# A change to a kernel

A Trainium2 kernel in raw Bass. Each change is traced through the code before it is run; then its result is given, and at the end why.

## The inputs

From the reference program:

~~~python
kernel_name = 'mk_seq_postln_d1_jaxref_r4_ce3286'
_drawn_inputs = setup_inputs
def setup_inputs(seed: int=0):
    np.random.seed(seed)
    _w = jnp.asarray
    def _L0_attn_setup():
        import jax, jax.numpy as jnp
        import numpy as np
        NUM_HEADS = 16
        ENCODER_DIM = 256
        HEAD_DIM = ENCODER_DIM // NUM_HEADS
        BATCH, SEQ_LEN = (2, 512)
        def alibi_slopes(num_heads):
            x = (2.0 ** 8) ** (1.0 / num_heads)
            return jnp.asarray([1.0 / x ** (i + 1) for i in range(num_heads)], dtype=jnp.float32)
        key = jax.random.key(seed)
        ks = jax.random.split(key, 9)
        d = ENCODER_DIM
        s = 0.02
        return {'inputs': jax.random.normal(ks[0], (BATCH, SEQ_LEN, d), dtype=jnp.float32), 'Wq': jax.random.normal(ks[1], (d, d), dtype=jnp.float32) * s, 'bq': jax.random.normal(ks[2], (d,), dtype=jnp.float32) * s, 'Wk': jax.random.normal(ks[3], (d, d), dtype=jnp.float32) * s, 'bk': jax.random.normal(ks[4], (d,), dtype=jnp.float32) * s, 'Wv': jax.random.normal(ks[5], (d, d), dtype=jnp.float32) * s, 'bv': jax.random.normal(ks[6], (d,), dtype=jnp.float32) * s, 'Wo': jax.random.normal(ks[7], (d, d), dtype=jnp.float32) * s, 'bo': jax.random.normal(ks[8], (d,), dtype=jnp.float32) * s}
    _L0_attn_in = _L0_attn_setup()
    def _L0_ffn_setup():
        import jax, jax.numpy as jnp
        import numpy as np
        E = 8
        key = jax.random.key(seed)
        k0, k1, k2, k3 = jax.random.split(key, 4)
        B, S, H, F = (4, 1024, 256, 1024)
        x = jax.random.normal(k0, (B, S, H), jnp.float32)
        Wr = jax.random.normal(k1, (E, H), jnp.float32) * 0.02
        W1 = jax.random.normal(k2, (E, H, F), jnp.float32) * 0.02
        b1 = jnp.zeros((E, F), jnp.float32)
        W2 = jax.random.normal(k3, (E, F, H), jnp.float32) * 0.02
        b2 = jnp.zeros((E, H), jnp.float32)
        return {'x': x, 'Wr': Wr, 'W1': W1, 'b1': b1, 'W2': W2, 'b2': b2}
    _L0_ffn_in = _L0_ffn_setup()
    _d = {'L0_attn_inputs': _L0_attn_in['inputs'], 'L0_attn_Wq': _L0_attn_in['Wq'], 'L0_attn_bq': _L0_attn_in['bq'], 'L0_attn_Wk': _L0_attn_in['Wk'], 'L0_attn_bk': _L0_attn_in['bk'], 'L0_attn_Wv': _L0_attn_in['Wv'], 'L0_attn_bv': _L0_attn_in['bv'], 'L0_attn_Wo': _L0_attn_in['Wo'], 'L0_attn_bo': _L0_attn_in['bo'], 'L0_ffn_Wr': _L0_ffn_in['Wr'], 'L0_ffn_W1': _L0_ffn_in['W1'], 'L0_ffn_b1': _L0_ffn_in['b1'], 'L0_ffn_W2': _L0_ffn_in['W2'], 'L0_ffn_b2': _L0_ffn_in['b2']}
    _x0 = _d['L0_attn_inputs']
    _d['L0_attn_inputs'] = jax.random.normal(jax.random.fold_in(jax.random.key(seed), 1), (16, 512, 256), dtype=_x0.dtype)
    del _x0
    return _d
def setup_inputs(seed=0):
    import zlib
    import numpy as np
    out = dict(_drawn_inputs(seed))
    spreads = {'L0_ffn_b1': (0.0, 0.8), 'L0_ffn_b2': (0.0, 0.601)}
    factors = {'L0_attn_Wq': 8.0,
     'L0_attn_bq': 35.298,
     'L0_attn_Wk': 8.0,
     'L0_attn_bk': 64.0,
     'L0_attn_bv': 8.0,
     'L0_attn_bo': 2.939,
     'L0_ffn_Wr': 8.0,
     'L0_ffn_W1': 3.968,
     'L0_ffn_W2': 3.695}
    for name, (base, spread) in spreads.items():
        noise = np.random.default_rng([zlib.crc32(name.encode()), seed]).standard_normal(out[name].shape)
        drawn = base * np.exp(spread * noise) if base else spread * noise
        out[name] = jnp.asarray(drawn.astype(out[name].dtype))
    for name, factor in factors.items():
        out[name] = (out[name] * factor).astype(out[name].dtype)
    return out
~~~

## The kernel

This version passes the check below. Parts that the changes do not touch are left out, as marked.

~~~python
from contextlib import ExitStack
import concourse.bass as bass
from concourse import mybir
F32 = mybir.dt.float32
F32R = mybir.dt.float32r
ALU = mybir.AluOpType
ACT = mybir.ActivationFunctionType
AX_X = mybir.AxisListType.X
P = 128
BATCH, SEQ, DIM = 16, 512, 256
HEADS, HEAD_DIM = 16, 16
TILES = SEQ // P
CH = DIM // P
GROUPS = HEADS // 4
EXPERTS, HIDDEN = 8, 1024
HC = HIDDEN // P
EPS = 1e-5
QSCALE = HEAD_DIM ** -0.5
HALF = 64
PAIRS = HEADS // 2
Q_HIGH, Q_LOW = (0, 2), (2, 1)
K_HIGH, K_LOW = (1, 2), (0, 1)
ROW_BIAS = 3 * HEAD_DIM
ROW_MAX = ROW_BIAS + 2
ROWS_MAX = ROW_MAX
ROWS_EXP = ROW_MAX + 2
LOADS = 12 * 16
M_LOADS = 4 * 16
STEPS = 64
MAX_FROM = 20
USES = ((7, "v", 0), (15, "v", 1), (19, "wo", 0), (23, "nm", 1), (31, "proj", 0),
        (35, "wo", 1), (43, "proj", 1), (51, "proj", 2), (55, "nm", 0), (63, "proj", 3),
        (3, "wr", 0), (7, "yt", 0), (11, "yt", 1))
IN_PARTS = ("proj", "v")
PART = 4
HIGH_AT = {19: 0, 27: 1}
LOW_AT = {22: 0, 27: 1}
STATS_AT = {33: 0, 49: 1}
KEEP_AT = 3
MOMENTS_AT = {41: 0, 57: 1}
NORM_AT = {1: 0, 9: 1}
INVERT_AT = 17
CTX_HIGH_AT = (59, 11)
KEPT = 2
MOVES = 5 * 16
SUMS = 64
SECOND_AT = {20: (2, 0), 22: (2, 1), 24: (3, 0), 26: (3, 1)}
SECOND_READ_AT = {52: 2, 54: 3}
PRESENT = {"proj": (0, 13), "v": (0, 14), ("nm", 0): (-1, 14), ("nm", 1): (0, 15),
           "wo": (2, 17), "wr": (15, 15), "yt": (15, 15)}
FIRST, LAST = -1, BATCH - 1
PRODUCTS_AT = {u: (i // CH, i % CH) for i, u in enumerate((27, 31, 39, 43, 47, 51, 55, 59))}
ASIDE = {(-1, 3): ("wo", 0, BATCH), (-1, 4): ("wo", 1, BATCH), (0, 4): ("wo", 0, BATCH + 1), (0, 5): ("wo", 1, BATCH + 1)}
READ_BEHIND = {(-1, 3): (-1, -1), (-1, 4): (-1, 2)}
SPLIT_WEIGHTS_AT = {13: 0, 16: 1, 37: 2, 41: 3}
SECOND_BEHIND = ((2,), (), (3,), (4,), (), (5,), (), (6, 7))
EPILOGUE_BEHIND = (3, 5, 7)
def within(s, lo, hi):
    return lo <= s <= hi
def uses_of(s):
    if s >= BATCH:
        return [(0, kind, i) for kind, i, at in ASIDE.values() if at == s]
    return [(u, kind, i) for u, kind, i in sorted(USES) if within(s, *PRESENT[(kind, i) if kind == "nm" else kind])]
def used(s, kind, i):
    order = [(k, j) for _, k, j in uses_of(s)]
    here = order.index((kind, i)) + 1
    return sum(len(uses_of(r)) for r in range(FIRST, s)) + here
def max_at(s, u):
    a, n = (s + 1, (u - MAX_FROM) // 2) if u >= MAX_FROM else (s, (u + STEPS - MAX_FROM) // 2)
    return [(a, n)] if u % 2 == 0 and within(a, 0, BATCH - 1) else []
class Linear:
    def __init__(self, pair, step, start):
        self.pair, self.step, self.start = pair, step, start
    def __add__(self, n):
        return Linear(self.pair, self.step, self.start + n)
    def __sub__(self, n):
        return self + -n
    def __mul__(self, n):
        return Linear(self.pair, self.step * n, self.start * n)
def count(x):
    return x.pair * x.step + x.start if isinstance(x, Linear) else x
def wait(eng, semaphore, x):
    if isinstance(x, Linear) or x > 0:
        eng.wait_ge(semaphore, count(x))
def layers(nc, io, y1, out, q_parts_dram, k_parts_dram, rows_dram, inv_dram):
    with ExitStack() as ctx:
        offsets = {}
        def sb(name, shape, dt=F32):
            offsets[name] = -(-nc.sbuf_base // 32) * 32
            return ctx.enter_context(nc.sbuf_tensor(name, shape, dt))
        def ps(name, shape):
            return ctx.enter_context(nc.psum_tensor(name, shape, F32))
        def sem(name):
            return ctx.enter_context(nc.semaphore(name))
# ... lines 95 to 100 left out
        xt = sb("xt", [P, CH, SEQ])
        xt_hi = sb("xt_hi", [P, CH, SEQ], F32R)
        xt_lo = sb("xt_lo", [P, CH, SEQ], F32R)
        parts = [sb(f"{n}_parts", [P, 2, CH, SEQ], F32R) for n in "qk"]
# ... lines 105 to 116 left out
        x_res = sb("x_res", [P, TILES, DIM])
# ... lines 118 to 127 left out
        def over(name, shape, tensor, dt=F32):
            return nc.alloc_sbuf_tensor_at(name, shape, dt, offset=offsets[tensor])
# ... lines 130 to 204 left out
        vo_lo = sem("vo_lo")
        first_full = sem("first_full")
        first_read = sem("first_read")
        first_values = sem("first_values")
        second_full = sem("second_full")
        second_read = sem("second_read")
        first_landed = [sem(f"first_landed{i}") for i in range(2)]
        cleared = sem("cleared")
        bv_wide = sem("bv_wide")
        bo_full = sem("bo_full")
        bo_ready = sem("bo_ready")
        x_in = sem("x_in")
        xres_in = sem("xres_in")
        xres_ready = sem("xres_ready")
        side_full = sem("side_full")
        side_read = sem("side_read")
        xt_high = sem("xt_high")
        xt_low = sem("xt_low")
        part_high = sem("part_high")
# ... lines 224 to 231 left out
        saved = [[sem(f"{n}{f}_saved") for f in range(CH)] for n in "qk"]
# ... lines 233 to 249 left out
        xt_view = io["inputs_turned"].rearrange("b (c p) s -> b p c s", p=P)
# ... lines 251 to 253 left out
        w1_view = io["L0_ffn_W1"][last_expert].rearrange("(c p) f -> p c f", p=P)
        w2_view = io["L0_ffn_W2"][last_expert].rearrange("(c p) n -> p c n", p=P)
        weights = [io[f"L0_attn_W{n}"].rearrange("(c p) n -> p c n", p=P) for n in "qkvo"]
        w_raw = [ctx_rows[:, i // 2, i % 2, :].rearrange("p (c n) -> p c n", c=CH) for i in range(4)]
        bv_cols = inv_wide[:, 0, 0:DIM].rearrange("p (c m) -> p c m", c=CH)
        ps_second = [ps_side, ps_pv, ps_exp[0], ps_exp[1]]
        block = ctx.enter_context(nc.Block())
        def landed_by(f, a):
            return a * LOADS + (LOADS if f else 0)
        def slots(eng, slot):
            for s in range(FIRST, LAST + 1):
                slot(s, s % 2)
        def f_slots(eng, f_slot):
            f_slot(-1, 1, True, False)
            f_slot(0, 0, True, True)
            with eng.Fori(0, (BATCH - 2) // 2) as pair:
                f_slot(Linear(pair, 2, 1), 1, True, True)
                f_slot(Linear(pair, 2, 2), 0, True, True)
            f_slot(BATCH - 1, 1, False, True)
        def asides(s, i):
            return [ASIDE[(s, i)]] if isinstance(s, int) and (s, i) in ASIDE else []
        def reads_behind(s, i):
            if not isinstance(s, int):
                return []
            return [use for at, use in ASIDE.items() if READ_BEHIND.get(at, at) == (s, i)]
        def has_a(s):
            return within(s, -1, BATCH - 3)
        def has_e(s):
            return within(s, 0, BATCH - 1)
        def has_w(s):
            return within(s, 1, BATCH)
        def has_o(s):
            return within(s, 2, BATCH + 1)
        def uses_at(s, u):
            return [(kind, i) for at, kind, i in uses_of(s) if at == u]
        def load_stack(eng, k, a, e, f, columns=range(PAIRS // CH), signal=None):
            dram, stack, blocks = ((q_parts_dram, qs, (Q_HIGH, Q_LOW)), (k_parts_dram, ks, (K_HIGH, K_LOW)))[k]
            eng.wait_ge(saved[k][f], a * 32 + 32)
            c, cs = 4 * f + columns[0], len(columns)
            for part in range(2):
                first, times = blocks[part]
                for odd in range(2):
                    for again in range(times):
                        row = HALF * odd + (first + again) * HEAD_DIM
                        eng.dma_start(stack[e][row:row + HEAD_DIM, c:c + cs, :].bitcast(F32),
                                      dram[part, 2 * c:2 * c + 2 * cs].rearrange("(c t) r n -> t r c n", t=2)[odd]
                                      ).then_inc(landed[f] if signal is None else signal, 16)
        @block.sync
        def _(sync):
            sync.dma_start(rows_dram, io["rows"]).then_inc(rows_in, 16)
            sync.dma_start(w_raw[0], weights[0]).then_inc(weight_in[0], 16)
            sync.dma_start(xt[:], xt_view[0]).then_inc(x_in, 16)
            sync.dma_start(w_raw[1], weights[1]).then_inc(weight_in[1], 16)
            for i, n in enumerate("qk"):
                for c in range(CH):
                    sync.dma_start(b_qk[:, i, c:c + 1], io[f"L0_attn_b{n}"][c * P:(c + 1) * P].rearrange("(p a) -> p a", a=1)).then_inc(const_in, 16)
            sync.dma_start(w_raw[2], weights[2]).then_inc(weight_in[2], 16)
            sync.dma_start(w_raw[3], weights[3]).then_inc(weight_in[3], 16)
            for c in range(CH):
                sync.dma_start(bv[:, c:c + 1], io["L0_attn_bv"][c * P:(c + 1) * P].rearrange("(p a) -> p a", a=1)).then_inc(bias_in, 16)
            sync.dma_start(bo[:], io["L0_attn_bo"].partition_broadcast(P)).then_inc(bias_in, 16)
            sync.dma_start(ident[:], io["identity"]).then_inc(ident_in, 16)
            def bias_rows(i):
                for odd in range(2):
                    row = HALF * odd + ROW_BIAS
                    sync.dma_start(qs[i][row:row + 2].bitcast(F32), rows_dram[2:4, odd]).then_inc(rows_set[i], 16)
                    sync.dma_start(ks[i][row:row + 4].bitcast(F32), rows_dram[:, odd]).then_inc(rows_set[i], 16)
            def save(a, f, k):
                if a == 1 and f == 0:
                    for pair in range(2):
                        sync.wait_ge(first_landed[pair], LOADS)
                wait(sync, landed[f], landed_by(f, a - 1))
                for dram in ((q_parts_dram, k_parts_dram)[k],):
                    for part in range(2):
                        if part == 0:
                            sync.wait_ge(part_high, a * 4 + 2 * f + k + 1)
                        elif a == 0:
                            sync.wait_ge(first_read, 2 * f + k + 1)
                        elif a == 1:
                            sync.wait_ge(second_read, 2 * f + k + 1)
                        else:
                            sync.wait_ge(side_read, used(a - 2, "proj", 2 * f + k))
                        sync.dma_start(dram[part, 8 * f:8 * f + 8], parts[k][:, part, f, :].bitcast(F32)).then_inc(saved[k][f], 16)
            def load(a, e, f, columns=range(PAIRS // CH), signal=None, which=(0, 1)):
                for k in which:
                    load_stack(sync, k, a, e, f, columns, signal)
            def maxima(s, e, f):
                sync.wait_ge(side_read, used(s, "nm", f))
                for odd in range(2):
                    for part in range(2):
                        row = HALF * odd + ROW_MAX + part
                        sync.dma_start(qs[e][row:row + 1, 4 * f:4 * f + 4, :].bitcast(F32),
                                       m_parts[f][4 * odd:4 * odd + 4, part:part + 1, :].bitcast(F32)).then_inc(m_landed[f], 16)
            def keep(w):
                sync.wait_ge(ln_done, w * 2 + 2)
                sync.dma_start(y_view[w], normed[:]).then_inc(y_saved, 16)
            def move(b, g):
                sync.wait_ge(ctx_kept, b * GROUPS + g + 1)
                wait(sync, ct_low, 2 * (b - 1))
                for j in range(4):
                    row = (4 * g + j) * HEAD_DIM % P
                    sync.dma_start(ctx_rows[row:row + HEAD_DIM, b % 2, g // 2, :],
                                   ctx_t[32 * j:32 * j + HEAD_DIM, g % KEPT, :]).then_inc(ctx_moved[g % KEPT], 16)
                sync.dma_start(sums[b % 2][32 * g:32 * g + 32, :],
                               ctx_t[HEAD_DIM:P:32, g % KEPT, :].rearrange("j (a n) -> j a n", n=SUMS)).then_inc(ctx_moved[g % KEPT], 16)
            def store_reciprocals(b):
                wait(sync, inv_landed, b * 32)
                sync.wait_ge(inv_done, b + 1)
                sync.dma_start(inv_dram.rearrange("h (a n) -> (h a) n", n=SUMS), sums[b % 2][:]).then_inc(inv_saved, 16)
            def widen(b):
                wait(sync, ctx_scaled, b)
                sync.wait_ge(inv_saved, b * 16 + 16)
                for c in range(CH):
                    sync.dma_start(inv_wide[:, c, :], inv_dram[8 * c:8 * c + 8].rearrange("h (a n) -> h a n", a=1).to_broadcast([8, HEAD_DIM, SEQ])
                                   ).then_inc(inv_landed, 16)
            def load_feed_forward():
                sync.dma_start(w1_raw[:], w1_view).then_inc(w1_in, 16)
                sync.dma_start(w2_raw[:], w2_view).then_inc(w2_in, 16)
                sync.dma_start(wr_raw[:], io["L0_ffn_Wr"]).then_inc(f_const_in, 16)
                sync.dma_start(b1_raw[:], io["L0_ffn_b1"][last_expert].rearrange("(c p) -> c p", p=P)).then_inc(f_const_in, 16)
                sync.dma_start(b2[:], io["L0_ffn_b2"][last_expert].partition_broadcast(P)).then_inc(b2_in, 16)
            def load_first_rows():
                sync.wait_ge(y_saved, 16 * 2)
                sync.wait_ge(xt_low, 2 * BATCH)
                sync.dma_start(y_turn[0][:], y_view[0]).then_inc(y_turn_in[0], 16)
                sync.dma_start(y_turn[1][:], y_view[1]).then_inc(y_turn_in[1], 16)
                sync.dma_start(y_res[0][:], y_view[0]).then_inc(y_res_in[0], 16)
                sync.dma_start(y_res[1][:], y_view[1]).then_inc(y_res_in[1], 16)
            def slot(s, e):
# ... lines 383 to 399 left out
                if has_a(s):
                    sync.wait_ge(xt_low, s * 2 + 6)
                    if s + 3 < BATCH:
                        sync.dma_start(xt[:], xt_view[s + 3]).then_inc(x_in, 16)
                if has_w(s):
                    widen(s - 1)
                if has_a(s):
                    save(s + 2, 0, 0)
                if has_e(s):
                    move(s, 1)
                if s == BATCH - 2:
                    load_feed_forward()
                if has_w(s):
                    if has_o(s):
                        sync.wait_ge(side_read, used(s, "wo", 1))
                    sync.dma_start(x_res[:], x_view[s - 1]).then_inc(xres_in, 16)
                if has_a(s):
                    save(s + 2, 0, 1)
                    wait(sync, exp_full, s * STEPS + STEPS // 2)
                    load(s + 2, e, 0)
                if has_e(s):
                    move(s, 2)
                if has_a(s):
                    save(s + 2, 1, 0)
                if within(s, -1, BATCH - 2):
                    maxima(s, 1 - e, 0)
                if s == BATCH - 2:
                    load_first_rows()
            sync.wait_ge(rows_in, 16)
            bias_rows(0)
            sync.wait_ge(xt_low, 2)
            sync.dma_start(xt[:], xt_view[1]).then_inc(x_in, 16)
            save(0, 0, 0)
            save(0, 0, 1)
            load(0, 0, 0, (0, 1), first_landed[0], which=(0,))
            sync.wait_ge(first_landed[0], LOADS)
            load(0, 0, 0, (2, 3), first_landed[1], which=(0,))
            save(0, 1, 0)
            save(0, 1, 1)
            load(0, 0, 1, which=(0,))
            bias_rows(1)
            slots(sync, slot)
            def f_slot(s, e, has_n, has_f):
                if isinstance(s, int) and s < 0:
                    return
                if has_n:
# ... lines 446 to 462 left out
            sync.wait_ge(side_read, used(BATCH, "wo", 1))
            sync.dma_start(x_res[:], x_view[BATCH - 1]).then_inc(xres_in, 16)
            def f_store(w):
                sync.wait_ge(f_ln_done, count(w + 1))
                sync.dma_start(out_view[count(w)], f_normed[:]).then_inc(out_saved, 16)
            def f_store_last():
                for t in range(TILES):
                    sync.wait_ge(f_ln_done, BATCH + t)
                    sync.dma_start(out_view[BATCH - 1][:, t, :], f_normed[:, t, :]).then_inc(out_saved, 16)
# ... lines 472 to 475 left out
        def _(pe):
            def three_products(out, pairs):
                n = len(pairs)
                for i, (l_hi, l_lo, r_hi, r_lo) in enumerate(pairs):
                    nc.tensor.matmul(out, l_hi, r_hi, start=i == 0, stop=False)
                    nc.tensor.matmul(out, l_hi, r_lo, start=False, stop=False)
                    last = nc.tensor.matmul(out, l_lo, r_hi, start=False, stop=i == n - 1)
                return last
            def scores_for_exp(b, e, u):
                tick, j = u // 4, u % 4
                head, kt = 4 * (tick // 4) + j, tick % 4
                c, low = head // 2, HALF * (head % 2)
                if u % (STEPS // 2) == 0:
                    pe.wait_ge(m_landed[u // (STEPS // 2)], b * M_LOADS + M_LOADS)
                wait(pe, exp_done, b * STEPS + u - 1)
                nc.tensor.matmul(ps_exp[u % 2][:], ks[e][low:low + ROWS_EXP, c, kt * P:(kt + 1) * P],
                                 qs[e][low:low + ROWS_EXP, c, :], start=True, stop=True).then_inc(exp_full, 1)
            def probs_times_values(b, e, tick):
                g, kt = tick // 4, tick % 4
                if kt == 0:
                    wait(pe, ctx_kept, b * GROUPS + g)
                pe.wait_ge(exp_done, b * STEPS + 4 * tick + 4)
                for j in range(4):
                    last = nc.tensor.matmul(ps_pv[32 * j:32 * j + 32, :], vals[e][:, kt, 4 * g + j, :],
                                            probs[:, 4 * (tick % 2) + j, :], start=kt == 0, stop=kt == 3)
                last.then_inc(pv_done, 1)
            def scores_for_max(a, e, n):
                c, qt = n // TILES, n % TILES
                if a == 0 and n in (0, 8):
                    pe.wait_ge(first_landed[n // 8], LOADS)
                elif n % 16 == 0:
                    pe.wait_ge(landed[n // 16], landed_by(n // 16, a))
# ... lines 508 to 517 left out
            def second_projection(i, c):
                if i == 0:
                    pe.wait_ge(xt_low, 3 + c)
                if (i, c) == (1, 0):
                    pe.wait_ge(bo_ready, 1)
                if (i, c) == (2, 0):
                    pe.wait_ge(first_values, 2)
                k, f = i % 2, i // 2
                at = slice(f * P, (f + 1) * P)
                out = ps_second[i][:]
                nc.tensor.matmul(out, w_hi[:, k, c, at], xt_hi[:, c], start=c == 0, stop=False)
                nc.tensor.matmul(out, w_hi[:, k, c, at], xt_lo[:, c], start=False, stop=False)
                last = nc.tensor.matmul(out, w_lo[:, k, c, at], xt_hi[:, c], start=False, stop=c == CH - 1)
                if c == CH - 1:
                    last.then_inc(second_full, 1)
# ... lines 533 to 588 left out
            def values_bias():
                pe.wait_ge(bv_wide, CH)
                pe.wait_ge(weight_in[3], 16)
                for c in range(CH):
                    last = nc.tensor.matmul(ps_pv[:, 0:DIM], bv_cols[:, c], w_raw[3][:, c], start=c == 0, stop=c == CH - 1)
                last.then_inc(bo_full, 1)
# ... lines 595 to 621 left out
            def turn_rows(n, e, c):
                if c == 0:
                    pe.wait_ge(y_turn_in[1 - e], count(n * 8 + (16 - 8 * (1 - e))))
                wait(pe, t_read, n * 2 + c - 3)
                for t in range(TILES):
                    last = nc.tensor.transpose(ps_t[c][:, t * P:(t + 1) * P], y_turn[1 - e][:, t, c * P:(c + 1) * P], ident[:])
                last.then_inc(t_full, 1)
# ... lines 629 to 711 left out
        def _(act):
            def exponential(b, e, u):
                tick = u // 4
                if u % 4 == 0:
                    wait(act, pv_done, b * 16 + tick - 1)
                act.wait_ge(exp_full, b * STEPS + u + 1)
                nc.scalar.activation(probs[:, u % 8, :], ps_exp[u % 2][:], ACT.Exp).then_inc(exp_done, 1)
            def keep_context(b, s, g):
                act.wait_ge(pv_done, b * 16 + 4 * g + 4)
                wait(act, ctx_moved[g % KEPT], (b * GROUPS + g) // KEPT * MOVES)
                nc.scalar.activation(ctx_t[:, g % KEPT, :], ps_pv[:], ACT.Copy).then_inc(ctx_kept, 1)
            def context_high(i, w):
                act.wait_ge(ctx_scaled, w + 1)
                if w > 0:
                    act.wait_ge(side_full, used(w + 1, "wo", 1))
                nc.scalar.activation(ct_hi[:, i], ctx_rows[:, w % 2, i], ACT.Copy).then_inc(ct_high, 1)
            def input_high(i, b):
                if i == 0:
                    act.wait_ge(x_in, b * 16 + 16)
                    if b > 0:
                        act.wait_ge(side_full, used(b - 2, "v", 1))
                nc.scalar.activation(xt_hi[:, i], xt[:, i], ACT.Copy).then_inc(xt_high, 1)
            def first_projection(i):
                k, f = i % 2, i // 2
                act.wait_ge(first_full, i + 1)
                nc.scalar.activation(parts[k][:, 0, f, :], ps_max[f][:, k, :], ACT.Identity,
                                     bias=b_qk[:, k, f:f + 1]).then_inc(part_high, 1)
            def second_projection(i):
                k, f = i % 2, i // 2
                act.wait_ge(second_full, i + 1)
                act.wait_ge(saved[k][f], 32)
                nc.scalar.activation(parts[k][:, 0, f, :], ps_second[i][:], ACT.Identity,
                                     bias=b_qk[:, k, f:f + 1]).then_inc(part_high, 1)
            def first_value(i):
                act.wait_ge(first_full, 4 + i + 1)
                nc.scalar.activation(vals[0][:, 2 * i:2 * i + 2, :, 0:HEAD_DIM],
                                     ps_exp[i][:].rearrange("p (t h d) -> p t h d", t=2, h=HEADS), ACT.Copy).then_inc(first_values, 1)
            def weight_high(i):
                act.wait_ge(weight_in[i], 16)
                nc.scalar.activation(w_hi[:, i], w_raw[i], ACT.Copy).then_inc(vo_hi, 1)
            def read(kind, i, s, e):
                act.wait_ge(side_full, used(s, kind, i))
                if kind == "proj":
                    k, f = i % 2, i // 2
                    wait(act, saved[k][f], s * 32 + 64)
                    nc.scalar.activation(parts[k][:, 0, f, :], ps_side[:], ACT.Identity,
                                         bias=b_qk[:, k, f:f + 1]).then_inc(part_high, 1)
                if kind == "v":
                    if i == 0:
# ... lines 761 to 765 left out
                if kind == "nm":
                    wait(act, m_landed[i], (s if i else s + 1) * M_LOADS)
                    nc.scalar.activation(m_parts[i][:, 0, :], ps_side[0:8, :], ACT.Copy, scale=-1.0).then_inc(nm_high, 1)
            def slot(s, e):
# ... lines 770 to 788 left out
            input_high(1, 0)
            weight_high(2)
            act.wait_ge(const_in, 16 * 4)
            act.wait_ge(weight_hi, 3)
            for i in range(4):
                first_projection(i)
            load_stack(act, 1, 0, 0, 0, (0, 1), first_landed[0])
            act.wait_ge(cleared, 4)
            first_value(0)
            first_value(1)
            second_projection(0)
            second_projection(1)
            load_stack(act, 1, 0, 0, 0, (2, 3), first_landed[1])
            weight_high(3)
            load_stack(act, 1, 0, 0, 1)
            second_projection(2)
            second_projection(3)
            slots(act, slot)
            keep_context(BATCH - 1, BATCH, GROUPS - 1)
            act.wait_ge(side_read, used(BATCH - 1, "wr", 0))
# ... lines 809 to 829 left out
        def _(dve):
# ... lines 831 to 835 left out
            def weight(i):
                scale = QSCALE if i == 0 else 1.0
                dve.wait_ge(weight_in[i], 16)
                nc.vector.tensor_scalar(w_hi[:, i], w_raw[i], scale, None, ALU.mult).then_inc(weight_hi, 1)
                dve.wait_ge(weight_hi, i + 1)
                nc.vector.scalar_tensor_tensor(out=w_lo[:, i], in0=w_raw[i], scalar=scale, in1=w_hi[:, i].bitcast(F32),
                                               op0=ALU.mult, op1=ALU.subtract).then_inc(weight_lo, 1)
            def first_projection(i):
                k, f = i % 2, i // 2
                dve.wait_ge(part_high, i + 1)
                nc.vector.scalar_tensor_tensor(out=parts[k][:, 1, f, :], in0=ps_max[f][:, k, :], scalar=b_qk[:, k, f:f + 1],
                                               in1=parts[k][:, 0, f, :].bitcast(F32), op0=ALU.add, op1=ALU.subtract).then_inc(first_read, 1)
            def row_max(a, n):
                c, qt = n // TILES, n % TILES
                dve.wait_ge(max_full, a * 32 + n + 1)
                nc.vector.tensor_reduce(mx[:, c // 4, qt, :].rearrange("p (o c) -> p o c", o=2)[:, :, c % 4:c % 4 + 1],
                                        ps_max[n % 2][:], AX_X, ALU.max).then_inc(max_read, 1)
            def read(kind, i, s, e):
                if kind == "proj":
                    k, f = i % 2, i // 2
                    dve.wait_ge(part_high, s * 4 + 8 + i + 1)
                    nc.vector.scalar_tensor_tensor(out=parts[k][:, 1, f, :], in0=ps_side[:], scalar=b_qk[:, k, f:f + 1],
                                                   in1=parts[k][:, 0, f, :].bitcast(F32), op0=ALU.add, op1=ALU.subtract).then_inc(side_read, 1)
                if kind == "wr":
                    dve.wait_ge(side_full, used(s, kind, i))
# ... lines 861 to 863 left out
                    dve.wait_ge(wr_high, 1)
                    nc.vector.tensor_tensor(wr[:, :, 1], turned, wr[:, :, 0].bitcast(F32), ALU.subtract).then_inc(side_read, 1)
                if kind == "yt":
                    dve.wait_ge(yt_high, i + 1)
                    nc.vector.tensor_tensor(yt_lo[:, i], ps_side[:], yt_hi[:, i].bitcast(F32), ALU.subtract).then_inc(side_read, 1)
                if kind == "wo":
                    dve.wait_ge(side_full, used(s, kind, i))
# ... lines 871 to 873 left out
                    nc.vector.tensor_tensor(res[:, 2 * i:2 * i + 2, :], ps_side[:].rearrange("p (t d) -> p t d", t=2),
                                            x_res[:, 2 * i:2 * i + 2, :], ALU.add).then_inc(side_read, 1)
                if kind == "nm":
                    b = s if i else s + 1
                    dve.wait_ge(nm_high, s * 2 + 1 + (1 if i else 2))
                    nc.vector.scalar_tensor_tensor(out=m_parts[i][:, 1, :], in0=ps_side[0:8, :], scalar=-1.0, in1=m_parts[i][:, 0, :].bitcast(F32),
                                                   op0=ALU.mult, op1=ALU.subtract).then_inc(side_read, 1)
            def invert(w):
                for r in range(KEPT):
                    dve.wait_ge(ctx_moved[r], (w + 1) * GROUPS // KEPT * MOVES)
                nc.vector.reciprocal(sums[w % 2][:], sums[w % 2][:]).then_inc(inv_done, 1)
            def split_weight(step):
# ... lines 886 to 889 left out
                if step == 1:
                    dve.wait_ge(w1_high, 1)
                    nc.vector.tensor_tensor(w1_lo, w1_raw[:], w1_hi.bitcast(F32), ALU.subtract).then_inc(w1_low, 1)
                if step == 2:
                    dve.wait_ge(w2_in, 16)
                    nc.vector.tensor_copy(w2_hi, w2_raw[:]).then_inc(w2_high, 1)
                if step == 3:
                    dve.wait_ge(w2_high, 1)
                    nc.vector.tensor_tensor(w2_lo, w2_raw[:], w2_hi.bitcast(F32), ALU.subtract).then_inc(w2_low, 1)
            def input_low(i, b):
                dve.wait_ge(xt_high, b * 2 + i + 1)
                nc.vector.tensor_tensor(xt_lo[:, i], xt[:, i], xt_hi[:, i].bitcast(F32), ALU.subtract).then_inc(xt_low, 1)
            def statistics(i, s):
                dve.wait_ge(side_read, used(s, "wo", i))
                for t in (2 * i, 2 * i + 1):
                    nc.vector.bn_stats(stats[:, t, :], res[:, t, :]).then_inc(ln_stats, 1)
            def means(i, w):
                for t in (2 * i, 2 * i + 1):
                    dve.wait_ge(ln_stats, w * TILES + t + 1)
                    dve.sem_inc(dve_through)
                    nc.vector.bn_aggr(moments[:, t, :], stats[:, t, :]).then_inc(ln_moments, 1)
            def normalise(i, w):
                if i == 0:
                    dve.wait_ge(ln_rstd, w * 2 + 2)
                    wait(dve, y_saved, w * 16)
                for t in (2 * i, 2 * i + 1):
                    last = nc.vector.tensor_scalar(normed[:, t, :], res[:, t, :], moments[:, t, 0:1], rstd[:, t:t + 1],
                                                   ALU.subtract, ALU.mult)
                last.then_inc(ln_done, 1)
# ... lines 919 to 943 left out
            dve.wait_ge(const_in, 16 * 4)
            nc.vector.tensor_scalar(b_qk[:, 0], b_qk[:, 0], QSCALE, None, ALU.mult).then_inc(weight_hi, 1)
            dve.wait_ge(weight_hi, 3)
            for i in range(4):
                first_projection(i)
            def second_projection(i):
                k, f = i % 2, i // 2
                dve.wait_ge(part_high, 4 + i + 1)
                nc.vector.scalar_tensor_tensor(out=parts[k][:, 1, f, :], in0=ps_second[i][:], scalar=b_qk[:, k, f:f + 1],
                                               in1=parts[k][:, 0, f, :].bitcast(F32), op0=ALU.add, op1=ALU.subtract).then_inc(second_read, 1)
            dve.wait_ge(bias_in, 16 * 3)
            for c in range(CH):
                nc.vector.tensor_copy(bv_cols[:, c], bv[:, c:c + 1].to_broadcast([P, P])).then_inc(bv_wide, 1)
            dve.wait_ge(x_in, 16 * 2)
            dve.wait_ge(first_full, 6)
            for i in range(CH):
                nc.vector.tensor_copy(xt_hi[:, i], xt[:, i]).then_inc(xt_high, 1)
                input_low(i, 1)
            dve.wait_ge(bo_full, 1)
            nc.vector.tensor_tensor(bo[:], ps_pv[:, 0:DIM], bo[:], ALU.add).then_inc(bo_ready, 1)
            second_projection(0)
            second_projection(1)
            slots(dve, slot)
            def column(x):
                return x.rearrange("p (t a) -> p t a", a=1)
            def epilogue(s, e, t):
                dve.wait_ge(f2_full, count(s * TILES + t + 1))
                if isinstance(s, int) and s == 0 and t == 0:
# ... lines 972 to 984 left out
            def f_normalise(w):
                if isinstance(w, int) and w < 0:
                    return
                wait(dve, out_saved, w * 16)
                for t in range(TILES):
                    last = nc.vector.tensor_scalar(f_normed[:, t, :], f_res[:, t, :], f_moments[:, t, 0:1], f_rstd[:, t:t + 1],
                                                   ALU.subtract, ALU.mult)
                last.then_inc(f_ln_done, 1)
            def f_normalise_last(t):
                dve.wait_ge(f_ln_rstd, (BATCH - 1 + t) * 2 + 2)
                if t == 0:
                    dve.wait_ge(out_saved, (BATCH - 1) * 16)
                nc.vector.tensor_scalar(f_normed[:, t, :], f_res[:, t, :], f_moments[:, t, 0:1], f_rstd[:, t:t + 1],
                                        ALU.subtract, ALU.mult).then_inc(f_ln_done, 1)
            def gates(s, e):
                dve.wait_ge(r_exp, count(s + 1))
                nc.vector.tensor_reduce(column(total[:]), expd[:], AX_X, ALU.add).then_inc(r_step, 1)
                dve.wait_ge(r_step, count(s * 6 + 4))
                nc.vector.reciprocal(f_inv[:], total[:]).then_inc(r_step, 1)
                dve.wait_ge(r_step, count(s * 6 + 5))
                nc.vector.tensor_tensor(column(gate[e][:]), expd[:, :, last_expert:EXPERTS], column(f_inv[:]),
                                        ALU.mult).then_inc(r_step, 1)
                dve.wait_ge(r_step, count(s * 6 + 6))
            def f_slot(s, e, has_n, has_f):
# ... lines 1009 to 1011 left out
                if has_n and not begin:
                    for c in range(CH):
                        dve.wait_ge(t_high, count(n * 2 + c - 1))
                        nc.vector.tensor_tensor(yt_lo[:, c], ps_t[c][:], yt_hi[:, c].bitcast(F32), ALU.subtract).then_inc(t_read, 1)
                if begin:
                    normalise(0, BATCH - 3)
# ... lines 1018 to 1082 left out
            def add_bias(w):
                pool.wait_ge(xres_in, w * 16 + 16)
                nc.gpsimd.tensor_tensor(x_res[:], x_res[:], bo[:].rearrange("p (a d) -> p a d", a=1).to_broadcast([P, TILES, DIM]),
                                        ALU.add).then_inc(xres_ready, 1)
            def deviations(w):
                pool.wait_ge(ln_moments, w * TILES + TILES)
                pool.sem_inc(pool_through)
                nc.gpsimd.tensor_scalar(rstd[:].rearrange("p (t a) -> p t a", a=1), moments[:, :, 1:2], EPS, None, ALU.add).then_inc(ln_rstd, 1)
                pool.wait_ge(ln_rstd, w * 2 + 1)
                nc.gpsimd.tensor_tensor(rstd[:], rstd[:], power[:], ALU.pow).then_inc(ln_rstd, 1)
            def scale(w):
                pool.wait_ge(inv_landed, w * 32 + 32)
                nc.gpsimd.tensor_tensor(ctx_rows[:, w % 2], ctx_rows[:, w % 2], inv_wide[:], ALU.mult).then_inc(ctx_scaled, 1)
            def context_low(i, w):
                pool.wait_ge(ct_high, w * 2 + i + 1)
                nc.gpsimd.tensor_tensor(ct_lo[:, i], ctx_rows[:, w % 2, i], ct_hi[:, i].bitcast(F32), ALU.subtract).then_inc(ct_low, 1)
            def slot(s, e):
                if has_w(s - 1):
                    context_low(1, s - 2)
                if has_w(s):
                    scale(s - 1)
                    add_bias(s - 1)
                if has_o(s):
                    deviations(s - 2)
                if has_w(s):
                    context_low(0, s - 1)
                if s == LAST:
                    context_low(1, s - 1)
# ... lines 1111 to 1140 left out
def build(nc, io, out):
    y1 = nc.dram_tensor("attn_out", [BATCH, SEQ, DIM], F32, kind="Internal").ap()
    q_parts = nc.dram_tensor("q_parts_dram", [2, HEADS, HEAD_DIM, SEQ], F32, kind="Internal").ap()
    k_parts = nc.dram_tensor("k_parts_dram", [2, HEADS, HEAD_DIM, SEQ], F32, kind="Internal").ap()
    rows = nc.dram_tensor("rows_dram", [4, 2, PAIRS, SEQ], F32, kind="Internal").ap()
    inv = nc.dram_tensor("inv_dram", [HEADS, SEQ], F32, kind="Internal").ap()
    layers(nc, io, y1, out, q_parts, k_parts, rows, inv)
_INS = ['L0_attn_inputs', 'L0_attn_Wq', 'L0_attn_bq', 'L0_attn_Wk', 'L0_attn_bk', 'L0_attn_Wv', 'L0_attn_bv',
        'L0_attn_Wo', 'L0_attn_bo', 'L0_ffn_Wr', 'L0_ffn_W1', 'L0_ffn_b1', 'L0_ffn_W2', 'L0_ffn_b2']
def constants():
    import numpy as np
    base = (2.0 ** 8) ** (1.0 / HEADS)
    slopes = np.asarray([1.0 / base ** (i + 1) for i in range(HEADS)], np.float32)
    bias = slopes[:, None] * np.arange(SEQ, dtype=np.float32)[None, :]
    upper = bias.view(np.uint32) & np.uint32(0xFFFFF000)
    ones = np.ones_like(bias)
    parts = np.stack([upper.view(np.float32), bias - upper.view(np.float32), ones, ones])
    rows = np.ascontiguousarray(parts.reshape(4, PAIRS, 2, SEQ).transpose(0, 2, 1, 3))
    return {"identity": np.eye(P, dtype=np.float32), "rows": rows}
def kernel(**inputs):
# ... lines 1161 to 1167 left out
    for name, a in [(n, inputs[n]) for n in _INS] + [("inputs_turned", turned)] + list(constants().items()):
        a = np.ascontiguousarray(a)
        arrays[f"in_{name}"] = a
        io[name] = nc.dram_tensor(f"in_{name}", a.shape, mybir.dt.from_np(a.dtype), kind="ExternalInput").ap()
    out = nc.dram_tensor("out", (BATCH, SEQ, DIM), F32, kind="ExternalOutput").ap()
# ... lines 1173 to 1176 left out
~~~

## The check

Each version is built for the chip and then run in the instruction-level simulator with its race detector on. The run must end, and the outputs must be finite and agree with the reference within bounds. A version can fail by a data race, a semaphore race, a deadlock, NaN or inf, wrong values, a read of memory that it has not written, or a refusal by the build. The simulator fills memory that was never written with NaN and refuses most reads of bytes that still belong to an earlier tile.

## Change 1, to the kernel above

~~~diff
--- before.py
+++ after.py
@@ -31,6 +31,7 @@
 USES = ((7, "v", 0), (15, "v", 1), (19, "wo", 0), (23, "nm", 1), (31, "proj", 0),
         (35, "wo", 1), (43, "proj", 1), (51, "proj", 2), (55, "nm", 0), (63, "proj", 3),
         (3, "wr", 0), (7, "yt", 0), (11, "yt", 1))
+FIRST_TURN = 51
 IN_PARTS = ("proj", "v")
 PART = 4
 HIGH_AT = {19: 0, 27: 1}
@@ -44,8 +45,8 @@
 KEPT = 2
 MOVES = 5 * 16
 SUMS = 64
-SECOND_AT = {20: (2, 0), 22: (2, 1), 24: (3, 0), 26: (3, 1)}
-SECOND_READ_AT = {52: 2, 54: 3}
+SECOND_AT = {24: (2, 0), 28: (2, 1), 32: (3, 0), 36: (3, 1)}
+SECOND_READ_AT = {26: 0, 28: 1, 52: 2, 54: 3}
 PRESENT = {"proj": (0, 13), "v": (0, 14), ("nm", 0): (-1, 14), ("nm", 1): (0, 15),
            "wo": (2, 17), "wr": (15, 15), "yt": (15, 15)}
 FIRST, LAST = -1, BATCH - 1
@@ -60,6 +61,8 @@
 def uses_of(s):
     if s >= BATCH:
         return [(0, kind, i) for kind, i, at in ASIDE.values() if at == s]
+    if s == FIRST:
+        return [(FIRST_TURN, "nm", 0)]
     return [(u, kind, i) for u, kind, i in sorted(USES) if within(s, *PRESENT[(kind, i) if kind == "nm" else kind])]
 def used(s, kind, i):
     order = [(k, j) for _, k, j in uses_of(s)]
@@ -208,12 +211,14 @@
         first_values = sem("first_values")
         second_full = sem("second_full")
         second_read = sem("second_read")
+        first_saved = [sem(f"first_saved{i}") for i in range(2)]
         first_landed = [sem(f"first_landed{i}") for i in range(2)]
         cleared = sem("cleared")
         bv_wide = sem("bv_wide")
         bo_full = sem("bo_full")
         bo_ready = sem("bo_ready")
         x_in = sem("x_in")
+        x_next_in = sem("x_next_in")
         xres_in = sem("xres_in")
         xres_ready = sem("xres_ready")
         side_full = sem("side_full")
@@ -257,6 +262,7 @@
         w_raw = [ctx_rows[:, i // 2, i % 2, :].rearrange("p (c n) -> p c n", c=CH) for i in range(4)]
         bv_cols = inv_wide[:, 0, 0:DIM].rearrange("p (c m) -> p c m", c=CH)
         ps_second = [ps_side, ps_pv, ps_exp[0], ps_exp[1]]
+        xt_next = x_res[:].rearrange("p t d -> p (t d)").rearrange("p (c n) -> p c n", c=CH)
         block = ctx.enter_context(nc.Block())
         def landed_by(f, a):
             return a * LOADS + (LOADS if f else 0)
@@ -286,9 +292,9 @@
             return within(s, 2, BATCH + 1)
         def uses_at(s, u):
             return [(kind, i) for at, kind, i in uses_of(s) if at == u]
-        def load_stack(eng, k, a, e, f, columns=range(PAIRS // CH), signal=None):
+        def load_stack(eng, k, a, e, f, columns=range(PAIRS // CH), signal=None, stored=None):
             dram, stack, blocks = ((q_parts_dram, qs, (Q_HIGH, Q_LOW)), (k_parts_dram, ks, (K_HIGH, K_LOW)))[k]
-            eng.wait_ge(saved[k][f], a * 32 + 32)
+            eng.wait_ge(saved[k][f] if stored is None else stored, a * 32 + 32)
             c, cs = 4 * f + columns[0], len(columns)
             for part in range(2):
                 first, times = blocks[part]
@@ -312,6 +318,7 @@
             for c in range(CH):
                 sync.dma_start(bv[:, c:c + 1], io["L0_attn_bv"][c * P:(c + 1) * P].rearrange("(p a) -> p a", a=1)).then_inc(bias_in, 16)
             sync.dma_start(bo[:], io["L0_attn_bo"].partition_broadcast(P)).then_inc(bias_in, 16)
+            sync.dma_start(xt_next, xt_view[1]).then_inc(x_next_in, 16)
             sync.dma_start(ident[:], io["identity"]).then_inc(ident_in, 16)
             def bias_rows(i):
                 for odd in range(2):
@@ -403,7 +410,7 @@
                         sync.dma_start(xt[:], xt_view[s + 3]).then_inc(x_in, 16)
                 if has_w(s):
                     widen(s - 1)
-                if has_a(s):
+                if has_a(s) and s != FIRST:
                     save(s + 2, 0, 0)
                 if has_e(s):
                     move(s, 1)
@@ -413,29 +420,41 @@
                     if has_o(s):
                         sync.wait_ge(side_read, used(s, "wo", 1))
                     sync.dma_start(x_res[:], x_view[s - 1]).then_inc(xres_in, 16)
-                if has_a(s):
+                if has_a(s) and s != FIRST:
                     save(s + 2, 0, 1)
                     wait(sync, exp_full, s * STEPS + STEPS // 2)
-                    load(s + 2, e, 0)
+                    load(s + 2, e, 0, which=(0,))
                 if has_e(s):
                     move(s, 2)
-                if has_a(s):
-                    save(s + 2, 1, 0)
                 if within(s, -1, BATCH - 2):
                     maxima(s, 1 - e, 0)
+                if s == FIRST:
+                    save(s + 2, 0, 0)
+                    save(s + 2, 0, 1)
+                if has_a(s):
+                    load(s + 2, e, 0, which=(0, 1) if s == FIRST else (1,))
+                    save(s + 2, 1, 0)
                 if s == BATCH - 2:
                     load_first_rows()
             sync.wait_ge(rows_in, 16)
             bias_rows(0)
-            sync.wait_ge(xt_low, 2)
-            sync.dma_start(xt[:], xt_view[1]).then_inc(x_in, 16)
-            save(0, 0, 0)
-            save(0, 0, 1)
-            load(0, 0, 0, (0, 1), first_landed[0], which=(0,))
-            sync.wait_ge(first_landed[0], LOADS)
-            load(0, 0, 0, (2, 3), first_landed[1], which=(0,))
+            def save_half(k, h):
+                dram = (q_parts_dram, k_parts_dram)[k]
+                for part in range(2):
+                    if h == 0 and part == 0:
+                        sync.wait_ge(part_high, k + 1)
+                    elif h == 0:
+                        sync.wait_ge(first_read, k + 1)
+                    sync.dma_start(dram[part, 4 * h:4 * h + 4], parts[k][HALF * h:HALF * h + HALF, part, 0, :].bitcast(F32)
+                                   ).then_inc(saved[k][0] if h else first_saved[k], 16)
+            save_half(0, 0)
+            save_half(1, 0)
+            load_stack(sync, 0, 0, 0, 0, (0, 1), first_landed[0], first_saved[0])
+            save_half(0, 1)
+            save_half(1, 1)
             save(0, 1, 0)
             save(0, 1, 1)
+            load(0, 0, 0, (2, 3), first_landed[1], which=(0,))
             load(0, 0, 1, which=(0,))
             bias_rows(1)
             slots(sync, slot)
@@ -727,8 +746,8 @@
                 nc.scalar.activation(ct_hi[:, i], ctx_rows[:, w % 2, i], ACT.Copy).then_inc(ct_high, 1)
             def input_high(i, b):
                 if i == 0:
-                    act.wait_ge(x_in, b * 16 + 16)
-                    if b > 0:
+                    act.wait_ge(x_in, max(b * 16, 16))
+                    if b > 1:
                         act.wait_ge(side_full, used(b - 2, "v", 1))
                 nc.scalar.activation(xt_hi[:, i], xt[:, i], ACT.Copy).then_inc(xt_high, 1)
             def first_projection(i):
@@ -739,6 +758,8 @@
             def second_projection(i):
                 k, f = i % 2, i // 2
                 act.wait_ge(second_full, i + 1)
+                if f == 0:
+                    act.wait_ge(first_saved[k], 32)
                 act.wait_ge(saved[k][f], 32)
                 nc.scalar.activation(parts[k][:, 0, f, :], ps_second[i][:], ACT.Identity,
                                      bias=b_qk[:, k, f:f + 1]).then_inc(part_high, 1)
@@ -792,14 +813,14 @@
             act.wait_ge(weight_hi, 3)
             for i in range(4):
                 first_projection(i)
-            load_stack(act, 1, 0, 0, 0, (0, 1), first_landed[0])
+            load_stack(act, 1, 0, 0, 0, (0, 1), first_landed[0], first_saved[1])
             act.wait_ge(cleared, 4)
             first_value(0)
             first_value(1)
+            weight_high(3)
+            load_stack(act, 1, 0, 0, 0, (2, 3), first_landed[1])
             second_projection(0)
             second_projection(1)
-            load_stack(act, 1, 0, 0, 0, (2, 3), first_landed[1])
-            weight_high(3)
             load_stack(act, 1, 0, 0, 1)
             second_projection(2)
             second_projection(3)
@@ -897,8 +918,9 @@
                     dve.wait_ge(w2_high, 1)
                     nc.vector.tensor_tensor(w2_lo, w2_raw[:], w2_hi.bitcast(F32), ALU.subtract).then_inc(w2_low, 1)
             def input_low(i, b):
+                source = xt_next if b == 1 else xt
                 dve.wait_ge(xt_high, b * 2 + i + 1)
-                nc.vector.tensor_tensor(xt_lo[:, i], xt[:, i], xt_hi[:, i].bitcast(F32), ALU.subtract).then_inc(xt_low, 1)
+                nc.vector.tensor_tensor(xt_lo[:, i], source[:, i], xt_hi[:, i].bitcast(F32), ALU.subtract).then_inc(xt_low, 1)
             def statistics(i, s):
                 dve.wait_ge(side_read, used(s, "wo", i))
                 for t in (2 * i, 2 * i + 1):
@@ -954,15 +976,13 @@
             dve.wait_ge(bias_in, 16 * 3)
             for c in range(CH):
                 nc.vector.tensor_copy(bv_cols[:, c], bv[:, c:c + 1].to_broadcast([P, P])).then_inc(bv_wide, 1)
-            dve.wait_ge(x_in, 16 * 2)
+            dve.wait_ge(x_next_in, 16)
             dve.wait_ge(first_full, 6)
             for i in range(CH):
-                nc.vector.tensor_copy(xt_hi[:, i], xt[:, i]).then_inc(xt_high, 1)
+                nc.vector.tensor_copy(xt_hi[:, i], xt_next[:, i]).then_inc(xt_high, 1)
                 input_low(i, 1)
             dve.wait_ge(bo_full, 1)
             nc.vector.tensor_tensor(bo[:], ps_pv[:, 0:DIM], bo[:], ALU.add).then_inc(bo_ready, 1)
-            second_projection(0)
-            second_projection(1)
             slots(dve, slot)
             def column(x):
                 return x.rearrange("p (t a) -> p t a", a=1)
~~~

### Trace

1. Hunks in order.
- `FIRST_TURN = 51`: position of `("nm", 0)` in slot -1 (was 55).
- `SECOND_AT`: PE's `second_projection(2/3, c)` moves to 24, 28, 32, 36. `SECOND_READ_AT` gains 26: 0 and 28: 1 (banks `ps_side`, `ps_pv`).
- `uses_of(FIRST)` returns only `nm 0`.
- New semaphores: `first_saved[2]`, `x_next_in`.
- `xt_next`: a [P, 2, 512] view of `x_res`.
- `load_stack` gains `stored`.
- SP: a DMA of `xt_view[1]` into `xt_next`. In the slot, the f=0 saves of slot -1, the K load and `save(s+2,1,0)` move behind `maxima`.
- SP prologue: `save_half` in 64-partition halves; the `xt` load of batch 1 and two waits go.
- ACT: `input_high` counts, an extra wait in `second_projection`, prologue order.
- DVE: `input_low` source, `x_next_in`, two reads moved into slot -1.

2. Slot -1 uses. Before, `PRESENT` admitted only `("nm",0)` at s=-1: proj and v start at 0, wo at 2, wr and yt at 15. The new return has the same length, 1. So `used(-1,"nm",0)` stays 1 and every later count is the same.

3. Is the maximum ready at u=51? `max_at(-1,u)` gives a=0, n=(u-20)//2, so n=15 falls at u=50. Columns f=0 need n=0..15, so all their score products are issued before step 51. PE's own wait on `max_read` for this turn is left out. DVE's `nm` read waits `nm_high >= -2+1+2 = 1`, and `row_max(0,15)` at 50 precedes it.

4. The input of batch 1. Writer: the `xt_next` DMA, `x_next_in` = 16. Reader: DVE, after `dve.wait_ge(x_next_in, 16)`, copies it to `xt_hi`; `input_low(i,1)` reads the same view. Size: 4*256 = 1024 = 2*512 floats, so the view fits.
Can the later `x_res` load overwrite it? That load comes under `has_w(s)`, s>=1. SP already passed `sync.wait_ge(xt_low, s*2+6)` at s=-1, which is 4: two from batch 0, two from batch 1. Both DVE readers of each chunk are therefore done. Pool's `add_bias` follows `xres_in`. Closed.

5. `x_in` counts. Loads into `xt` are now batch 0 (16), batch 2 (32), batch 3 (48). `max(b*16,16)` gives 16, 32, 48 for b=0, 2, 3. ACT would need b=1 only if it handled that batch, and DVE does. The batch 2 load waits `xt_low >= 4`, which covers batch 0's reads of `xt`. `b > 1` keeps the `side_full` wait for b=2: `used(0,"v",1)`. Counts agree.

6. Half saves. h=0 puts partitions 0..63 (heads 0..3) into `dram[part, 0:4]`, two DMAs, `first_saved[k]` = 32. h=1 puts 64..127 into heads 4..7, `saved[k][0]` = 32. Both sides hold 64*512 elements. The waits for k=0 are `part_high` 1 and `first_read` 1, for k=1 are 2 and 2; h=1 is issued later on SP and inherits them.
Loads of columns (0,1) read heads 0..3 and wait `first_saved[k] >= 32`; columns (2,3) read heads 4..7 and wait `saved[k][0] >= 32`. Each load is 2*(2+1)=6 DMAs, so Q plus K bring 12*16 = `LOADS` to each `first_landed`. The removed wait on `first_landed[0]` guarded no memory: its columns differ and its semaphore differs.

7. Reuse of `parts`. ACT's `second_projection(0/1)` waits both `first_saved[k] >= 32` and `saved[k][0] >= 32`, so both halves have left. DVE writes the low part after `part_high`, inheriting that. The DRAM rows are rewritten by `save(1,0,k)` only after both `first_landed` reach `LOADS`. Then `saved[k][0]` reaches 64, which `load(1,1,0)` expects (1*32+32). Nothing is left over for first-half bytes.

8. Does moving DVE's reads of i=0, 1 into slot -1 form a cycle? DVE at u=26 waits `part_high` 5. ACT supplies it after `second_full` 1 and the half saves. PE's product i=0 needs `xt_low` 3 and 4, and i=1 needs `bo_ready`; DVE gives all of them before `slots`. The removed block had DVE waiting for these products before any `row_max`, so PE cannot have needed a `row_max` first.
ACT then waits `second_full` 3, from PE at u=28 (n=4 there). Reuse of the two `ps_max` banks needs about `max_read` 3, from DVE at u=24, before the read at 26. At u=36, `second_projection(3,1)` closes `second_full` 4; n=8 there needs `first_landed[1]`, whose SP and ACT loads wait on first-projection saves. No cycle.

9. `ps_side`: can PE's turn at 51 overwrite bank data that DVE still reads? `second_projection(0)` on DVE is at 26, before `row_max(0,15)` on the same queue; the turn consumes what that reduction wrote. The Trainium skill says VectorE is strict FIFO; the semaphore of the later reduction orders the earlier read. `ps_pv` is read at 28 and next written in slot 0.

10. `ps_exp`: the early turn now comes before DVE's reads at 52 and 54. Formerly `nm` at 55 followed them, so `m_landed[0]` implied both reads. Does PE's `scores_for_exp(0,0,0)` now overwrite `ps_exp[0]` too soon? Its printed wait, `m_landed[0] >= 64`, no longer covers DVE's read of i=2.
Before slot 0, however, PE issues maxima up to n=21 at u=62. `ps_max[n % 2]` means n=21 may start only after `row_max(0,19)`, which belongs to u=58, behind 52 and 54 on DVE. The wait itself is in the left-out part of `scores_for_max`, but without it the two banks would race in every slot. ACT's reads of these banks precede its slots. The hazard is covered by another chain.

11. SP's new slot order. At s=-1: `maxima` waits `side_read` 1, then `save(1,0,0)` and `save(1,0,1)` want `part_high` 5, 6 and `second_read` 1, 2; all are reachable. `load(1,1,0)` brings 12 DMAs to `landed[0]` = `LOADS`, which `landed_by(0,1)` asks. `save(1,1,0)` wants `second_read` 3, at u=52.
Middle, s=5: Q loads after `exp_full >= 352`, K after `maxima(5)` at u=55; K inherits the same `exp_full` wait, so `ks[e]` columns 0..3 are free. PE needs them in slot 6 at u=20. `save(7,1,0)` wants `part_high` 31, from u=51, earlier than the turn at 55.
Last, s=13: `has_a` true and `maxima` true; s=14 has only `maxima`. No trip loses a load.

12. ACT prologue. `weight_high(3)` waits `weight_in[3]` and reads `w_raw[3]`; moving it earlier changes no writer. `load_stack(act,1,0,0,0,(2,3),...)` waits `saved[1][0] >= 32` from SP's fourth `save_half`, which needs `first_read` and `part_high` already raised, and on SP also stands behind the waits for `rows_in` and `first_saved[0]`, which SP's own earlier DMAs raise. `vo_hi` still gets the same increments. Nothing waits backwards.

13. Forecast: no fault found. The riskiest new access is PE's slot 0 write of `ps_exp` against DVE's reads at 52 and 54, closed by the `ps_max[n % 2]` reuse up to n=21; the `x_res` alias is closed by `sync.wait_ge(xt_low, s*2 + 6)`. The remaining doubt is in the left-out slot bodies. A pass is expected.

Verdict before the run: it passes the check (chance of passing: 80 in 100).

### Result

The version passed the check. It also gave the right result on a Trainium2 chip.

## Why change 1 passed

A near version failed with a semaphore race:

~~~text
SemaphoreRace: SP (I-76) increments semaphore 162:x_in from 16 to 32 and is not ordered after Activation (I-9365)'s wait for it >= 16, which can be met by SP (I-65) (incremented it to 16) and also by this update: on hardware the wait may pass after either.
~~~

From that version to this one:

~~~diff
--- before.py
+++ after.py
@@ -219,4 +219,5 @@
         bo_ready = sem("bo_ready")
         x_in = sem("x_in")
+        x_next_in = sem("x_next_in")
         xres_in = sem("xres_in")
         xres_ready = sem("xres_ready")
@@ -318,5 +319,5 @@
                 sync.dma_start(bv[:, c:c + 1], io["L0_attn_bv"][c * P:(c + 1) * P].rearrange("(p a) -> p a", a=1)).then_inc(bias_in, 16)
             sync.dma_start(bo[:], io["L0_attn_bo"].partition_broadcast(P)).then_inc(bias_in, 16)
-            sync.dma_start(xt_next, xt_view[1]).then_inc(x_in, 16)
+            sync.dma_start(xt_next, xt_view[1]).then_inc(x_next_in, 16)
             sync.dma_start(ident[:], io["identity"]).then_inc(ident_in, 16)
             def bias_rows(i):
@@ -746,5 +747,5 @@
             def input_high(i, b):
                 if i == 0:
-                    act.wait_ge(x_in, b * 16 + 16)
+                    act.wait_ge(x_in, max(b * 16, 16))
                     if b > 1:
                         act.wait_ge(side_full, used(b - 2, "v", 1))
@@ -976,5 +977,5 @@
             for c in range(CH):
                 nc.vector.tensor_copy(bv_cols[:, c], bv[:, c:c + 1].to_broadcast([P, P])).then_inc(bv_wide, 1)
-            dve.wait_ge(x_in, 16 * 2)
+            dve.wait_ge(x_next_in, 16)
             dve.wait_ge(first_full, 6)
             for i in range(CH):
~~~

The easiest place to break was the unguarded early load of batch 1. SP now issues `sync.dma_start(xt_next, xt_view[1])` in its prologue, with no wait between it and the batch 0 load into `xt`.

The near version counted both loads on `x_in`. ACT's `act.wait_ge(x_in, b * 16 + 16)` at b=0 asks for 16, and the message says that I-65 or I-76 could meet it. I-65 is likely the `xt` load, I-76 the `xt_next` load and I-9365 the wait in `input_high(0, 0)`.

The rule comes from the message and from the Trainium skill's DMA page: two DMAs in flight on one semaphore can fill a wait with a mix of their engines' increments, so 16 does not prove that `xt` has landed.

Here `.then_inc(x_next_in, 16)` and `dve.wait_ge(x_next_in, 16)` separate the loads. The next `x_in` increment, 16 to 32, is batch 2's, behind `sync.wait_ge(xt_low, s * 2 + 6)` = 4. That follows the `xt_high` increments of ACT, which come after its wait. With one load fewer on `x_in`, `max(b * 16, 16)` gives 16, 32 and 48 for batches 0, 2 and 3. The original kernel kept one semaphore safe by `sync.wait_ge(xt_low, 2)` before the batch 1 load.

The trace in hindsight. The forecast was right. Steps 4 and 5 decide the case: step 4 pairs the `xt_next` load with `x_next_in`, and step 5 recounts `x_in` as 16, 32, 48 and finds `xt_low >= 4` before the batch 2 load. Step 5 uses that wait only for the bytes of `xt`; whether a second increment could meet ACT's wait for 16 was not asked, though the same line answers it. Step 13 ranks `ps_exp` as riskiest instead.

Steps 3, 8, 9 and 10 lean on left-out waits or slot positions, step 8 with "about max_read 3" and step 10 with the unseen `max_read` wait. The pass settles in the simulator that no race or deadlock arises there; the chip run gave right values.

To carry over. When a prefetch is moved ahead of the wait that kept it behind an earlier DMA, check whether both still increment one semaphore, and whether any consumer's wait for the first could be met by the second.
